# A change to a kernel

A Trainium2 kernel in raw Bass. Each change is traced through the code before it is run; then its result is given, and at the end why.

## The inputs

From the reference program:

~~~python
kernel_name = 'mk_flamingo_gated_d4_seqx_r8_ae5a50'
~~~

The reference program's inputs, by name, type and shape:

~~~text
x: float32 [4, 256, 128]
ctx_1024: float32 [4, 256, 128]
mask_BxS2_ff1: float32 [4, 256]
mask_BxS2_ik0: int32 [4, 256]
g_xattn: float32 [4]
g_ffn: float32 [4]
L0_xattn_Wq: float32 [128, 128]
L0_xattn_bq: float32 [128]
L0_xattn_Wk: float32 [128, 128]
L0_xattn_bk: float32 [128]
L0_xattn_Wv: float32 [128, 128]
L0_xattn_bv: float32 [128]
L0_xattn_Er: float32 [256, 8]
L0_ffn_Wr: float32 [128, 8]
L0_ffn_br: float32 [8]
L0_ffn_W1: float32 [8, 128, 512]
L0_ffn_b1: float32 [8, 512]
L0_ffn_W2: float32 [8, 128, 512]
L0_ffn_b2: float32 [8, 512]
L0_ffn_W3: float32 [8, 512, 128]
L0_ffn_b3: float32 [8, 128]
L1_xattn_Wq: float32 [128, 128]
L1_xattn_bq: float32 [128]
L1_xattn_Wk: float32 [128, 128]
L1_xattn_bk: float32 [128]
L1_xattn_Wv: float32 [128, 128]
L1_xattn_bv: float32 [128]
L1_ffn_clip_x: float32 [1]
L1_ffn_clip_down: float32 [1]
L1_ffn_w_gate: float32 [352, 128]
L1_ffn_w_up: float32 [352, 128]
L1_ffn_w_down: float32 [128, 352]
L2_xattn_WQ: float32 [128, 128]
L2_xattn_WK: float32 [128, 128]
L2_xattn_WV: float32 [128, 128]
L2_xattn_WO: float32 [128, 128]
L2_ffn_W1: float32 [8, 128, 256]
L2_ffn_b1: float32 [8, 256]
L2_ffn_W2: float32 [8, 256, 128]
L2_ffn_b2: float32 [8, 128]
L2_ffn_Wg: float32 [128, 8]
L2_ffn_bg: float32 [8]
L3_xattn_gamma_x: float32 [128]
L3_xattn_beta_x: float32 [128]
L3_xattn_gamma_l: float32 [128]
L3_xattn_beta_l: float32 [128]
L3_xattn_Wq: float32 [128, 512]
L3_xattn_Wkv: float32 [128, 1024]
L3_xattn_Wo: float32 [512, 128]
L3_ffn_gate_w: float32 [128, 8]
L3_ffn_Wu: float32 [8, 128, 32]
L3_ffn_Wv: float32 [8, 128, 32]
L3_ffn_Wo: float32 [8, 32, 128]
~~~

## The kernel

This version passes the check below. Parts that the changes do not touch are left out, as marked.

~~~python
from contextlib import ExitStack
import concourse.bass as bass
import numpy as np
from concourse import mybir
F32 = mybir.dt.float32
BF16 = mybir.dt.bfloat16
F32R = mybir.dt.float32r
U32 = mybir.dt.uint32
I32 = mybir.dt.int32
ALU = mybir.AluOpType
ACT = mybir.ActivationFunctionType
AX = mybir.AxisListType
P = 128
NB, S, D = 4, 256, 128
NT = NB * S // P
TOK = NB * S
NH, DH = 16, 8
NPART = 3
# ... lines 19 to 21 left out
CI, NI = 88, 4
# ... lines 23 to 28 left out
TAKE_AT = {0: (12, 14, 14, 16), 2: (8, 9, 11, 12)}
JOBS = {0: 8, 2: 4}
TURN, WEIGH = 2, 3
WIDE = 96
NB8 = 16 * NH3 * (DH3 + 1) + WIDE - (DH3 + 1)
# ... lines 34 to 44 stand in the diff
UNITS3 = [(2 * b + s, 2 * c + k, 1, 512) for b in range(NB) for c in range(4) for s in range(2) for k in range(2)]
N8, N1, N3 = len(UNITS8), len(UNITS1), len(UNITS3)
BASE = {0: 0, 1: N8, 2: N8 + N1, 3: 2 * N8 + N1}
UNITS = {0: UNITS8, 1: UNITS1, 2: UNITS8, 3: UNITS3}
LAST = {k: [i for i, u in enumerate(v) if i + 1 == len(v) or v[i + 1][0] != u[0]] for k, v in UNITS.items()}
GROUPS = {0: 0, 1: 8, 2: 12, 3: 20}
COPIER = ["V"] * (2 * N8 + N1) + ["AV"[i % 2] for i in range(N3)]
# ... lines 52 to 55 left out
def _plan_misc():
    m = []
    def add(name, n, who):
        m.extend((f"{name}.{i}", who) for i in range(n))
# ... lines 60 to 67 stand in the diff
        if i in EXTRA:
            m.append((EXTRA[i], "V" if EXTRA[i][0] == "v" else "A"))
    add("ln1", 2, "A"); add("router0", 1, "V"); add("cwT0", 2, "A"); add("yT0", 2, "V")
    add("v2", 2, "A"); add("ln2", 2, "A"); add("q1", 2, "A"); add("mean", 2, "A")
    add("wgT", 1, "A"); add("wuT", 1, "A"); add("wdT", 1, "A"); add("wdrow", 1, "A"); add("ln3", 2, "A")
    add("lnc", 2, "A"); add("xmax", 1, "V"); add("hmax", 1, "V")
    add("ln4", 2, "A"); add("q2", 2, "A")
    add("oT2", 2, "A"); add("wo2", 2, "V")
    add("ln5", 2, "A"); add("router2", 1, "V"); add("cwT2", 2, "A"); add("yT2", 2, "V")
    m.extend((f"kc.{c}.{n}", "A") for c in range(4) for n in range(2))
    add("vc", NT, "A")
    add("ln8", 2, "V")
    for c in range(4):
        for n in range(2):
            m.append((f"kl.{c}.{n}", "A")); m.append((f"q3.{c}.{n}", "A"))
    for t in range(NT):
        m.append((f"vl.{t}", "AV"[t % 2]))
    for r in range(ROUNDS3 + TAIL3):
        for behind, names in ((0, "rb.0 rb.1"), (1, "wo3"), (3, "ln9"), (4, "router3 uv.0"), (5, "uv.1"), (8, "sT"),
                              (9, "y3")):
            b = _batch3(r, behind)
            for name in names.split() if b is not None else ():
                name, _, t = name.partition(".")
                m.append((f"{name}.{2 * b + int(t)}" if t else f"{name}.{b}", "A" if name in ("rb", "ln9", "sT") else "V"))
# ... lines 92 to 95 left out
def build(nc, I, out):
    with ExitStack() as ctx:
        def sb(name, shape, dt=F32):
            return ctx.enter_context(nc.sbuf_tensor(name, shape, dt))
        def sem(name):
            return ctx.enter_context(nc.semaphore(name))
        def dram(name, shape, dt):
            return nc.dram_tensor(name, shape, dt, kind="Internal").ap()
# ... lines 104 to 108 left out
        cnT = sb("cnT", [P, TOK])
        arenaA = sb("arenaA", [P, 16384])
        QS = arenaA[0:STACK, 0:8192].bitcast(BF16).rearrange("p (b h t) -> p b h t", b=NB, h=NH)
        KS = arenaA[0:STACK, 8192:16384].bitcast(BF16).rearrange("p (b h t) -> p b h t", b=NB, h=NH)
# ... lines 113 to 120 stand in the diff
            return nc.alloc_sbuf_tensor_at(name, shape, F32R, offset=at)
        wh = place("wh", at_b, [P, 2, 1536])
        wl = place("wl", at_b + 4 * 3072, [P, 2, 1536])
        hh = place("hh", at_b + 4 * 6144, [P, 2, 512])
        hl = place("hl", at_b + 4 * 7168, [P, 2, 512])
        k2f = ctxr[:].rearrange("p t d -> p (t d)")
        k2parts = arenaB[:, 6144:7680].bitcast(BF16).rearrange("p (a t) -> p a t", a=NPART)
        k1f = cnT
        hh_more, hl_more = place("hh_more", at_b + 4 * 512, [P, 2, 512]), place("hl_more", at_b + 4 * 2048, [P, 2, 512])
        h1 = arenaB[:, 0:4096].rearrange("p (c t) -> p c t", c=NI)
        h1q = arenaB[:, 4096:6144].bitcast(BF16).rearrange("p (c t) -> p c t", c=NI)
        VX = arenaB[:, 0:8320].rearrange("p (k h e) -> p k h e", k=16, h=NH3)
# ... lines 133 to 148 left out
        v9 = sb("v9", [P, NT * NH * (DH + 1) + WIDE])
        V9 = v9[:, 0:NT * NH * (DH + 1)].rearrange("p (t h e) -> p t h e", t=NT, h=NH)
        VA = sb("VA", [P, NT, D + 1])
        Sx = sb("Sx", [P, 2, 512])
# ... lines 153 to 158 stand in the diff
        erp = sb("erp", [STACK, NPART, S], BF16)
        erf = sb("erf", [STACK, S])
        ES = sb("ES", [STACK, S], BF16)
        mk2 = sb("mk2", [P, NT])
# ... lines 163 to 197 left out
        def arrives(name, tile, group):
            group = group or name
            if group not in group_sem:
                group_sem[group] = sem("ld_" + group)
# ... lines 202 to 225 left out
        wg = load("wg", [CI, NI, D], group="ffn1"); wu = load("wu", [CI, NI, D], group="ffn1")
        wd = load("wd", [D, NI * CI], group="ffn1")
        lnp = load("lnp", [D, 4], group="layer3small")
        wr3 = load("wr3", [D, E], group="layer3small")
        def load_late(name, at, n):
            return arrives(name, arenaA[:, 12288 + at:12288 + at + n], "layer3")
        wq3, wkv3 = load_late("wq3", 0, 512), load_late("wkv3", 512, 1024)
        wo3 = load_late("wo3", 2048, 512).rearrange("p (c d) -> p c d", c=4)
        wuv = load_late("wuv", 2560, 512)
        wf3 = load_late("wf3", 3072, 256).rearrange("p (c d) -> p c d", c=2)
        ps = ctx.enter_context(nc.psum_tensor("ps", [P, 8, 512], F32))
        SC = [ps[:, 0, :], ps[:, 1, :]]
# ... lines 238 to 244 stand in the diff
        ld_x0, ld_x, ld_ctx, ld_er, ld_mrow = (sem("ld_" + n) for n in ("x0", "x", "ctx", "er", "mrow"))
        ld_ctxT = [sem(f"ld_ctxT{n}") for n in range(2)]
        stats_ready, moments_ready, variance_ready = sem("stats_ready"), sem("moments_ready"), sem("variance_ready")
        rstd_ready, rows_normed, x_updated = sem("rstd_ready"), sem("rows_normed"), sem("x_updated")
        misc_ready, misc_emptied_v, misc_emptied_a = sem("misc_ready"), sem("misc_emptied_v"), sem("misc_emptied_a")
        v_step, g_step = sem("v_step"), sem("g_step")
        nbq_ready, gates_ready = sem("nbq_ready"), sem("gates_ready")
        sig_exp, pool_consts, rinv_ready = sem("sig_exp"), sem("pool_consts"), sem("rinv_ready")
        kparts_ready, qparts_ready = sem("kparts_ready"), sem("qparts_ready")
# ... lines 254 to 262 stand in the diff
        weights_scaled = sem("weights_scaled")
        xmax_ready, hmax_ready, xq_ready = sem("xmax_ready"), sem("hmax_ready"), sem("xq_ready")
        hscale_ready, hclipped = sem("hscale_ready"), sem("hclipped")
        hq_ready0, hq_ready1 = sem("hq_ready0"), sem("hq_ready1")
        l1_gate, l1_silu, l1_up, l1_hidden, l1_down = (sem("l1_" + n) for n in ("gate", "silu", "up", "hidden", "down"))
        router_in, router_exp, cw_ready = sem("router_in"), sem("router_exp"), sem("cw_ready")
        moe = {l: {n: sem(f"moe{l}_{n}") for n in ("gate", "act", "up", "mixed", "hi", "lo", "down", "raw0", "raw1",
                                                   "w_hi", "w_lo", "x_hi", "x_lo", "weighed", "summed")} for l in (0, 2)}
        cw_stored, cw_loaded = sem("cw_stored"), [sem(f"cw_loaded{e}") for e in range(E)]
        rope_in, rope_done, vones = sem("rope_in"), sem("rope_done"), sem("vones")
        swapped = [sem(f"swapped{c}") for c in range(4)]
        heads_ready, pair_hi, pair_lo = sem("heads_ready"), sem("pair_hi"), sem("pair_lo")
        silu3, s3_ready, out_stored = sem("silu3"), sem("s3_ready"), sem("out_stored")
# ... lines 276 to 279 left out
        def emptied(eng, name):
            i = AT[name]
            eng.wait_ge(misc_emptied_v if MISC[i][1] == "V" else misc_emptied_a, EMPTIED[i])
        def filled(eng, name):
            eng.wait_ge(misc_ready, AT[name] + 1)
            return MB[AT[name] % 2]
        def copied(eng, u):
            eng.wait_ge(probsT_copied[COPIER[u]], sum(c == COPIER[u] for c in COPIER[:u + 1]))
        def rows_of(b):
            return slice(S * b, S * b + S)
# ... lines 290 to 296 left out
        def experts_taken(layer, j):
            at, first = TAKE_AT[layer][0:2], TAKE_AT[layer][2:4]
            return [(e, n) for e in range(E) for n in range(2) if j == (JOBS[layer] * e + at[n] if e else first[n])]
# ... lines 300 to 311 left out
        def _(sp):
            def fetch(name, ap):
                sp.dma_start(loads[name][0][:], ap).then_inc(loads[name][1], 16)
            xd, rows = I["x"].rearrange("(t p) d -> p t d", p=P), slice(2, NT)
            sp.dma_start(x[:, 0:2, :], xd[:, 0:2, :]).then_inc(ld_x0, 16)
            fetch("front", I["front"])
            sp.dma_start(x[:, rows, :], xd[:, rows, :]).then_inc(ld_x, 16)
            sp.dma_start(ctxT[:, 0:512], I["ctxT"][:, 0:512]).then_inc(ld_ctxT[0], 16)
            sp.dma_start(erf[:], I["er72"]).then_inc(ld_er, 16)
            sp.dma_start(ctxT[:, 512:1024], I["ctxT"][:, 512:1024]).then_inc(ld_ctxT[1], 16)
# ... lines 322 to 324 left out
            def store_queries(n, b):
                sp.wait_ge(qparts_ready, NPART * (NB * n + b + 1))
                sp.dma_start(qpd[n, b].rearrange("a d h t -> (d h) a t"), qparts[:, :, rows_of(b)]) \
                    .then_inc(qp_stored[b], 16)
            def store_keys(n, b):
                sp.wait_ge(kparts_ready, 2 * n + b // 2 + 1)
                for a in range(NPART):
                    sp.dma_start(kpd[n, b, :, a], (k2parts if n else kparts)[:, a, rows_of(b)]) \
                        .then_inc(kp_stored[b], 16)
            def stack_queries(n, b):
                sp.wait_ge(qp_stored[b], 16 * (n + 1))
                src = bass.AP(qpd.tensor, qpd[n, b].offset, [[NH * S, NPART * DH], [0, NPART], [1, NH * S]])
                sp.dma_start(QS[:, b].rearrange("p h t -> p (h t)"), src).then_inc(qs_loaded[b], 16)
            def stack_keys(n, b):
                sp.wait_ge(kp_stored[b], 16 * NPART * (n + 1))
                for a in range(NPART):
                    src = bass.AP(kpd.tensor, kpd[n, b].offset, [[NH * S, NPART * DH], [1, NH * S]])
                    sp.dma_start(KS[NPART * DH * a:NPART * DH * (a + 1), b].rearrange("p h t -> p (h t)"), src) \
                        .then_inc(ks_loaded[b], 16)
            def experts(layer, e):
                m, s = moe[layer], e % 2
                if e >= 2:
                    sp.wait_ge(m["w_lo"], PIECES[layer] * (e - 1))
                if layer == 0:
                    sp.dma_start(ring[:, s, 0:512], I["f1"][e]).then_inc(m[f"raw{s}"], 16)
                    sp.dma_start(ring[:, s, 512:1024], I["f2"][e]).then_inc(m[f"raw{s}"], 16)
                    sp.dma_start(ring[:, s, 1024:1536].rearrange("p (c d) -> p c d", c=4),
                                 I["f3"][e].rearrange("(c p) d -> p c d", p=P)).then_inc(m[f"raw{s}"], 16)
                else:
                    sp.dma_start(ring[:, s, 0:256], I["g1"][e]).then_inc(m[f"raw{s}"], 16)
                    sp.dma_start(ring[:, s, 256:512].rearrange("p (c d) -> p c d", c=2),
                                 I["g2"][e].rearrange("(c p) d -> p c d", p=P)).then_inc(m[f"raw{s}"], 16)
            def store_coefficients(i, layer):
                emptied(sp, f"cwT{layer}.1")
                sp.dma_start(cwd[i], cwT[:]).then_inc(cw_stored, 16)
                sp.wait_ge(cw_stored, 16 * (i + 1))
            def spread_coefficients(i, e):
                if e < E:
                    sp.dma_start(cwB[:, e, :], cwd[i, e].partition_broadcast(P)).then_inc(cw_loaded[e], 16)
# ... lines 364 to 406 stand in the diff
                fetch(n, I[n])
            for n in ("br0", "br2"):
                fetch(n, I[n].partition_broadcast(P))
            experts(0, 1)
            for b in range(NB):
                store_keys(1, b)
            for n in ("wq1", "wq2", "wv2", "wo2", "maski", "wr2", "gb1", "gb2"):
                fetch(n, I[n])
            sp.dma_start(ctxr[:], I["ctx"].rearrange("(t p) d -> p t d", p=P)).then_inc(ld_ctx, 16)
# ... lines 416 to 418 left out
            sp.wait_ge(scores_ready, N8)
            for b in range(NB):
                stack_keys(1, b)
# ... lines 422 to 427 left out
            sp.wait_ge(moe[0]["up"], JOBS[0] * E)
            sp.dma_start(closed, I["mrow"].partition_broadcast(P)).then_inc(ld_mrow, 16)
            for b in range(NB + 1):
                if b < NB:
                    store_queries(1, b)
                if b >= 1:
                    stack_queries(1, b - 1)
            experts(2, 0)
            experts(2, 1)
            sp.wait_ge(scores_ready, BASE[3])
# ... lines 438 to 448 left out
            for c in range(4):
                emptied(sp, f"kc.{c}.1")
                for p in range(0, P, HALF):
                    q = p + HALF if p % DH3 == 0 else p - HALF
                    sp.dma_start(k_swapped(c)[p:p + HALF], KT3[q:q + HALF, c, :, 0:S]).then_inc(swapped[c], 16)
            for b in range(NB):
                emptied(sp, f"y3.{b}")
                sp.dma_start(out[rows_of(b), :].rearrange("(t p) d -> p t d", p=P), x[:, 2 * b:2 * b + 2, :]) \
                    .then_inc(out_stored, 16)
            sp.wait_ge(out_stored, 16 * NB)
        @block.gpsimd
        def _(pool):
# ... lines 461 to 473 left out
            def rsqrt(n):
                for f in range(2):
                    s = slice(4 * f, 4 * f + 4)
                    pool.wait_ge(variance_ready, variance_step(n, f))
                    nc.gpsimd.tensor_tensor(rstd[:, s], veps[:, s], mhalf[:, s], ALU.pow).then_inc(rstd_ready, 1)
            def split_keys(name, i, part):
                k, parts = (k2f, k2parts) if name == "k2" else (kf, kparts)
                s = slice(512 * (i % 2), 512 * (i % 2) + 512)
                pool.wait_ge(keys_rounded, 2 * i + 1 + part)
                if part == 0:
                    emptied(pool, f"{name}.{i % 2}")
                    nc.gpsimd.tensor_tensor(k[:, s], k[:, s], parts[:, 0, s], ALU.subtract).then_inc(keys_left, 1)
                else:
                    nc.gpsimd.tensor_tensor(parts[:, 2, s], k[:, s], parts[:, 1, s], ALU.subtract).then_inc(kparts_ready, 1)
            pool.wait_ge(pool_consts, 1)
            for b in range(NB):
# ... lines 490 to 502 stand in the diff
            def split_piece(layer, e, k):
                m, s, a = moe[layer], e % 2, PIECE * k
                pool.wait_ge(m["w_hi"], PIECES[layer] * e + k + 1)
                nc.gpsimd.tensor_tensor(wl[:, s, a:a + PIECE], ring[:, s, a:a + PIECE],
# ... lines 507 to 513 left out
            def add_expert(layer, e, n):
                m, half = moe[layer], xnT[:, 512 * n:512 * n + 512]
                pool.wait_ge(m["weighed"], 2 * (e - 1) + n + 1)
                pool.wait_ge(m["summed"], 2 * (e - 1) + n + 1)
                nc.gpsimd.tensor_tensor(half, half, Sx[:, n, :], ALU.add).then_inc(m["summed"], 1)
            pool.wait_ge(pool_consts, 8)
            exponentials(0)
            for k in range(PIECES[0]):
                split_piece(0, 1, k)
            for e in range(E):
# ... lines 524 to 530 stand in the diff
            for n in (3, 4, 5, 6):
                rsqrt(n)
            m = moe[2]
            for k in range(PIECES[2]):
                split_piece(2, 0, k)
# ... lines 536 to 546 left out
            nc.gpsimd.memset(arenaB[:, 16 * NH3 * (DH3 + 1):], 0.0).then_inc(vones, 1)
# ... lines 548 to 553 left out
            def root(b):
                c = slice(2 * b, 2 * b + 2)
                pool.wait_ge(variance_ready, variance_step(9, 0) + b)
                nc.gpsimd.tensor_tensor(rstd[:, c], veps[:, c], mhalf[:, c], ALU.pow).then_inc(rstd_ready, 1)
            def expert_rows(t):
                b, s = t // 2, rows_of(t % 2)
                pool.wait_ge(cw_ready, 2 + b + 1)
                if b >= 1:
                    filled(pool, f"sT.{b - 1}")
                emptied(pool, f"uv.{t}")
# ... lines 564 to 580 left out
        def _(act):
            def take(name, dst, func=ACT.Copy, **kw):
                bank = filled(act, name)
                nc.scalar.activation(dst, bank, func, **kw).then_inc(misc_emptied_a, 1)
            def load_table(func):
                nc.scalar.activation(small[:, 60:61], ones[:, 0:1], func)
            def halves(name, dst, func=ACT.Copy, **kw):
# ... lines 588 to 596 stand in the diff
                act.wait_ge(min_ready, u + 1)
                if u >= 2:
                    act.wait_ge(probsT_ready, u - 1)
                for k in range(g):
# ... lines 601 to 603 left out
            def copy_probs(layer, i):
                u = BASE[layer] + i
                if COPIER[u] == "A":
# ... lines 607 to 609 left out
                    nc.scalar.activation(PT[:, u % 2, :], TP[u % 2], ACT.Copy).then_inc(probsT_copied["A"], 1)
            def round_chunk(g):
                if g >= 2:
                    act.wait_ge(scores_ready, BASE[3] + 4 * (g - 1))
                for hi, _, raw in chunk(g):
                    nc.scalar.activation(hi, raw, ACT.Copy).then_inc(pair_hi, 1)
            def latent_exps(u):
                i = u - BASE[3]
                b, j = i // 16, i % 4 // 2 * NH3 + i % 16 // 4 * 2 + i % 2
                act.wait_ge(min_ready, u + 1)
# ... lines 620 to 624 left out
            def latent_copy(u):
                act.wait_ge(probsT_ready, u + 1)
                act.wait_ge(pv_done, u - 3)
                nc.scalar.activation(turned_probs(u), TP[u % 2], ACT.Copy).then_inc(probsT_copied["A"], 1)
            def finished_batch(r):
                b = _batch3(r, 0)
                if b is not None:
                    if b >= 1:
                        act.wait_ge(s3_ready, 2 * b)
                    for s in range(2):
                        take(f"rb.{2 * b + s}", spread[:, s, :])
                b = _batch3(r, 8)
                if b is not None:
                    if b >= 1:
                        filled(act, f"y3.{b - 1}")
                    take(f"sT.{b}", Sx[:, 1, :])
                b = _batch3(r, 4)
                if b is not None:
                    bank = filled(act, f"ln9.{b}")
                    nc.scalar.activation(xnT[:, rows_of(b)], bank[:, 0:S], ACT.Copy).then_inc(misc_emptied_a, 1)
                for k in range(2):
                    b = _batch3(r, 5 + k)
                    if b is not None:
                        act.wait_ge(out_read, GROUPS[3] + b + 1)
                        bank = filled(act, f"uv.{2 * b + k}")
# ... lines 650 to 652 left out
                if b is not None:
                    act.wait_ge(router_in, 2 + b + 1)
                    c = slice(2 * b, 2 * b + 2)
# ... lines 656 to 667 left out
            def first_turned(b):
                bank = filled(act, f"ln0.{b}")
                nc.scalar.activation(xnT[:, rows_of(b)], bank[:, 0:S], ACT.Copy).then_inc(misc_emptied_a, 1)
            def first_queries(b):
                bank = filled(act, f"q0.{b}")
                nc.scalar.activation(qf[:, rows_of(b)], bank[:, 0:S], ACT.Identity, bias=nbq0, scale=-SLICE8) \
                    .then_inc(misc_emptied_a, 1)
            def other_keys(i):
# ... lines 676 to 688 left out
                if name in ("k1.0", "k1.1"):
                    n = int(name[-1])
                    loaded(act, "b1")
                    take(name, k1f[:, 512 * n:512 * n + 512], ACT.Identity, bias=b1[:, 1:2])
            def attention(layer):
                for i in range(len(UNITS[layer]) + WEIGH + 2):
                    if layer == 0 and i + LEAD < N8:
                        rel(i + LEAD)
# ... lines 697 to 702 left out
            def round_piece(layer, e, k):
# ... lines 704 to 710 left out
                nc.scalar.activation(wh[:, s, a:a + PIECE], ring[:, s, a:a + PIECE], ACT.Copy).then_inc(m["w_hi"], 1)
            def next_piece(layer, j):
                e, k = j // JOBS[layer], j % JOBS[layer]
                if e + 1 < E and k in PIECE_AT[layer]:
                    round_piece(layer, e + 1, PIECE_AT[layer].index(k))
            def round_rows(layer):
                emptied(act, f"ln{5 if layer else 1}.1")
                nc.scalar.activation(xh[:], xnT[:], ACT.Copy).then_inc(moe[layer]["x_hi"], 1)
            def take_coefficients(layer, j):
                n = j - COEF_AT[layer] - 1
                if n in (0, 1):
                    bank = filled(act, f"cwT{layer}.{n}")
                    nc.scalar.activation(cwT[:, 512 * n:512 * n + 512], bank[0:E, :], ACT.Copy).then_inc(misc_emptied_a, 1)
            def experts0():
                m = moe[0]
                for j in range(E * 8 + 1):
                    if j < E * 8:
# ... lines 728 to 731 left out
                        nc.scalar.activation(sg[:, j % 2, :], SC[j % 2], ACT.Silu, bias=hb1[:, e, c:c + 1]) \
# ... lines 733 to 736 left out
                    if j >= 1:
# ... lines 738 to 740 left out
                        nc.scalar.activation(hh[:, (j - 1) % 2, :], PR[:, (j - 1) % 2, :], ACT.Copy) \
# ... lines 742 to 744 left out
            def experts2():
                m = moe[2]
                for j in range(E * 4 + 1):
# ... lines 748 to 754 left out
                    if j >= 1:
                        hi, _, rows = hidden2(j - 1)
# ... lines 757 to 759 left out
                        nc.scalar.activation(hi, rows, ACT.Copy).then_inc(m["hi"], 1)
                    take_coefficients(2, j)
                    next_piece(2, j)
            def keys(name, k, parts, i, **kw):
                s = slice(512 * (i % 2), 512 * (i % 2) + 512)
                bank = filled(act, f"{name}.{i % 2}")
                nc.scalar.activation(parts[:, 0, s], bank, ACT.Identity, **kw).then_inc(keys_rounded, 1)
                nc.scalar.activation(k[:, s], bank, ACT.Identity, **kw).then_inc(misc_emptied_a, 1)
            def keys_part1(k, parts, i):
                s = slice(512 * (i % 2), 512 * (i % 2) + 512)
# ... lines 770 to 774 left out
            first_turned(0)
            act.wait_ge(nbq_ready, 1)
            first_queries(0)
            keys("k0", kf, kparts, 0, bias=b0[:, 1:2])
# ... lines 779 to 791 stand in the diff
                round_piece(0, 0, k)
            halves("ln1", xnT)
            round_rows(0)
            loaded(act, "hb1")
            experts0()
            for n in range(2):
                bank = filled(act, f"v2.{n}")
                for k in range(4):
                    ins = nc.scalar.activation(V9[:, 4 * n + k, :, 0:DH],
                                               bank[:, 128 * k:128 * k + 128].rearrange("p (h e) -> p h e", h=NH),
                                               ACT.Copy)
                ins.then_inc(misc_emptied_a, 1)
# ... lines 804 to 808 left out
            for n in range(2):
                bank = filled(act, f"mean.{n}")
                nc.scalar.activation(mean[:, 2 * n:2 * n + 2, :, :],
                                     bank[:, 0:2 * 144].rearrange("p (b h e) -> p b h e", b=2, h=NH), ACT.Copy,
                                     scale=1.0 / S).then_inc(misc_emptied_a, 1)
            for name, dst in (("wgT.0", wgT), ("wuT.0", wuT)):
                bank = filled(act, name)
                nc.scalar.activation(dst[:], bank[:, 0:NI * CI], ACT.Copy).then_inc(misc_emptied_a, 1)
            bank = filled(act, "wdT.0")
            nc.scalar.activation(wdT[:], bank[0:CI, :].rearrange("p (c d) -> p c d", c=NI), ACT.Copy) \
                .then_inc(misc_emptied_a, 1)
            bank = filled(act, "wdrow.0")
            nc.scalar.activation(wdrow[:], bank[:, 0:D], ACT.Copy).then_inc(misc_emptied_a, 1)
# ... lines 822 to 825 left out
            for j in range(2 * NI):
# ... lines 827 to 831 left out
                nc.scalar.activation(sg[0:CI, j % 2, :], SC[j % 2][0:CI, :], ACT.Silu,
# ... lines 833 to 848 left out
            for c in range(4):
                for n in range(2):
                    bank = filled(act, f"kc.{c}.{n}")
                    nc.scalar.activation(KT3[:, c, 2 * n:2 * n + 2, 0:S], bank.rearrange("p (b t) -> p b t", b=2),
                                         ACT.Copy).then_inc(misc_emptied_a, 1)
            act.wait_ge(vones, 2)
            def values(kind):
                for t in range(0, NT, 1 if kind == "vc" else 2):
                    k = 4 * (t // 2) + 2 * (kind == "vl") + t % 2
                    bank = filled(act, f"{kind}.{t}")
                    nc.scalar.activation(VX[:, k, :, 0:DH3], bank.rearrange("p (h e) -> p h e", h=NH3),
                                         ACT.Copy).then_inc(misc_emptied_a, 1)
            values("vc")
            for c in range(4):
                for n in range(2):
                    bank = filled(act, f"kl.{c}.{n}")
                    nc.scalar.activation(KT3[:, c, 2 * n:2 * n + 2, S:2 * S], bank.rearrange("p (b t) -> p b t", b=2),
                                         ACT.Copy).then_inc(misc_emptied_a, 1)
                    take(f"q3.{c}.{n}", QT3[:, c, 512 * n:512 * n + 512], scale=-float(DH3) ** -0.5)
# ... lines 868 to 870 left out
            emptied(act, "q3.3.1")
# ... lines 872 to 874 left out
        def _(dve):
# ... lines 876 to 880 left out
            def moments(n, src, tiles, k=None):
                for t in tiles:
                    if k is not None and k > 0:
                        dve.wait_ge(x_updated, NT * (k - 1) + t + 1)
                    nc.vector.bn_stats(st[:, t, :], src[:, t, :]).then_inc(stats_ready, 1)
# ... lines 886 to 892 left out
            def norm_rows(n, src, k=None, dst=None):
                for f in range(2):
                    moments(n, src, range(4 * f, 4 * f + 4), k)
                for t in range(NT):
                    if t % 4 == 0:
                        dve.wait_ge(rstd_ready, variance_step(n, t // 4))
                    nc.vector.tensor_scalar((dst or xn)[:, t, :], src[:, t, :], mv[:, t, 0:1], rstd[:, t:t + 1],
# ... lines 900 to 918 left out
            def everywhere(dst, src, name, ready):
                emptied(dve, "wdrow.0")
                nc.vector.tensor_scalar(diag[:], ident[:], src, None, ALU.mult).then_inc(ready, 1)
                bank = filled(dve, name)
                nc.vector.tensor_reduce(dst, bank[:, 0:P], AX.X, ALU.max).then_inc(misc_emptied_v, 1)
                emptied(dve, name)
            def take_rows(name, dst, add):
                bank = filled(dve, name)
                v = bank.rearrange("p (t e) -> p t e", t=4)
                nc.vector.tensor_tensor(dst, v, add, ALU.add).then_inc(misc_emptied_v, 1)
            def values8(name, bias, halves=(0, 1)):
                for n in halves:
                    bank = filled(dve, f"{name}.{n}")
                    for k in range(4):
                        dst = V9[:, 4 * n + k, :, 0:DH]
                        v = bank[:, 128 * k:128 * k + 128].rearrange("p (h e) -> p h e", h=NH)
                        if bias is None:
                            ins = nc.vector.tensor_copy(dst, v)
                        else:
                            ins = nc.vector.tensor_tensor(dst, v, bias[:].rearrange("p (h e) -> p h e", h=NH), ALU.add)
                    ins.then_inc(misc_emptied_v, 1)
            def split_queries(name, b, per=1):
# ... lines 941 to 943 left out
                emptied(dve, f"{name}.{b // per}")
# ... lines 945 to 952 left out
            def minima(layer, i):
                t, _, g, w = UNITS[layer][i]
                u = BASE[layer] + i
                dve.wait_ge(scores_ready, u + 1)
                if u >= 2:
                    dve.wait_ge(probs_ready, u - 1)
                if layer == 0:
# ... lines 960 to 966 stand in the diff
                        Sx[:, u % 2, k * w:(k + 1) * w], SC[u % 2][:, k * w:(k + 1) * w], added,
                        1.0, 3e38, ALU.add, ALU.min,
                        smin[:, u % 2, k:k + 1])
                ins.then_inc(min_ready, 1)
            def copy_probs(layer, i):
                u = BASE[layer] + i
                if COPIER[u] == "V":
# ... lines 974 to 976 left out
                    nc.vector.tensor_copy(PT[:, u % 2, :], TP[u % 2]).then_inc(probsT_copied["V"], 1)
            def finish(layer, k):
# ... lines 979 to 981 left out
                if layer in (0, 2):
# ... lines 983 to 992 left out
                    else:
                        m = mean[:, k // 2, :, 0:DH]
                        yv = y.rearrange("p (h e) -> p h e", h=NH)
                        d = sg[:, 1, 0:D]
# ... lines 997 to 999 left out
                elif layer == 1:
# ... lines 1001 to 1008 left out
            def other_values(i):
                if EXTRA.get(i - 2) in ("q0.2", "q0.3"):
                    split_queries("q0", int(EXTRA[i - 2][-1]))
                if EXTRA.get(i - 1) == "v0.1":
                    values8("v0", bv0, (1,))
# ... lines 1014 to 1017 left out
            def attention(layer):
                n = len(UNITS[layer])
                for i in range(n + WEIGH + 2):
# ... lines 1021 to 1026 left out
                    if i - WEIGH in LAST[layer]:
                        finish(layer, LAST[layer].index(i - WEIGH))
            def latent_minimum(u):
                dve.wait_ge(scores_ready, u + 1)
                dve.wait_ge(probs_ready, u - 1)
                nc.vector.tensor_reduce(smin[:, u % 2, 0:1], SC[u % 2], AX.X, ALU.min).then_inc(min_ready, 1)
            def latent_copy(u):
                dve.wait_ge(probsT_ready, u + 1)
                dve.wait_ge(pv_done, u - 3)
                nc.vector.tensor_copy(turned_probs(u), TP[u % 2]).then_inc(probsT_copied["V"], 1)
            def finished_batch(r):
                b = _batch3(r, -1)
                if b is not None:
                    dve.wait_ge(probs_ready, BASE[3] + 16 * (b + 1))
                    if b >= 1:
                        filled(dve, f"rb.{2 * b - 1}")
                    nc.vector.reciprocal(rinv3[:, b % 2, :], sums3[:, b % 2, :]).then_inc(rinv_ready, 1)
                b = _batch3(r, 0)
                if b is not None:
                    dve.wait_ge(pv_done, BASE[3] + 16 * (b + 1))
                    if b >= 1:
                        filled(dve, f"wo3.{b - 1}")
                    for s in range(2):
                        emptied(dve, f"rb.{2 * b + s}")
                        ins = nc.vector.tensor_tensor(sg[:, s, :], OB[s], spread[:, s, :], ALU.mult)
                    ins.then_inc(out_read, 1)
                b = _batch3(r, 2)
                if b is not None:
                    rows = x[:, 2 * b:2 * b + 2, :].rearrange("p t d -> p (t d)")
                    nc.vector.scalar_tensor_tensor(rows, filled(dve, f"wo3.{b}")[:, 0:S], tg[:, 3:4], rows,
                                                   ALU.mult, ALU.add).then_inc(misc_emptied_v, 1)
                    emptied(dve, f"wo3.{b}")
# ... lines 1059 to 1067 left out
                if b is not None:
                    rows = x[:, 2 * b:2 * b + 2, :].rearrange("p t d -> p (t d)")
                    nc.vector.scalar_tensor_tensor(rows, filled(dve, f"y3.{b}")[:, 0:S], tg[:, 7:8], rows,
# ... lines 1071 to 1087 left out
            def latent_router(b):
                c = slice(2 * b, 2 * b + 2)
                bank = filled(dve, f"router3.{b}")
                nc.vector.tensor_copy(lg[:, c, :], bank[:, 0:2 * E].rearrange("p (t e) -> p t e", t=2)) \
                    .then_inc(misc_emptied_v, 1)
                emptied(dve, f"router3.{b}")
# ... lines 1094 to 1104 left out
            def latent_gate(t):
                b, s = t // 2, rows_of(t % 2)
                bank = filled(dve, f"uv.{t}")
# ... lines 1108 to 1114 left out
            def latent_coefficients(b):
                c = slice(2 * b, 2 * b + 2)
# ... lines 1117 to 1132 left out
            def choose_experts(n, name, bias):
                bank = filled(dve, name)
# ... lines 1135 to 1146 left out
            def index_experts(n, half):
                for t in range(4 * half, 4 * half + 4):
                    ins = nc.vector.max_index(lix[:, t, :], lmx[:, t, :], lg[:, t, :])
                link(ins)
                if half == 1:
# ... lines 1152 to 1171 left out
            def route(layer, name, bias, j):
# ... lines 1173 to 1175 left out
                step = ROUTE_AT[layer].index(j)
# ... lines 1177 to 1201 left out
            def experts0():
                m = moe[0]
                for j in range(E * 8 + 9):
                    if j < E * 8:
# ... lines 1206 to 1211 left out
                        nc.vector.scalar_tensor_tensor(PR[:, j % 2, :], TP[j % 2], hb2[:, e, c:c + 1], sg[:, j % 2, :],
# ... lines 1213 to 1224 left out
            def experts2():
                m = moe[2]
                for j in range(E * 4 + 9):
                    if 1 <= j <= E * 4:
                        hi, lo, rows = hidden2(j - 1)
# ... lines 1230 to 1232 left out
                        nc.vector.tensor_tensor(lo, rows, hi.bitcast(F32), ALU.subtract).then_inc(m["lo"], 1)
                    route(2, "router2.0", br2, j)
                    weigh_expert(2, j)
            def add_half(name, n, gate):
                rows = x[:, 4 * n:4 * n + 4, :].rearrange("p t d -> p (t d)")
                nc.vector.scalar_tensor_tensor(rows, filled(dve, name), tg[:, gate:gate + 1], rows, ALU.mult, ALU.add) \
# ... lines 1239 to 1335 left out
            for j in range(2 * NI):
# ... lines 1337 to 1339 left out
                nc.vector.scalar_tensor_tensor(h1[0:CI, c, 512 * n:512 * n + 512], TP[j % 2][0:CI, :], fu[:, c:c + 1],
                                               sg[0:CI, j % 2, :], ALU.mult, ALU.mult).then_inc(l1_hidden, 1)
# ... lines 1342 to 1359 left out
            for n in range(2):
# ... lines 1361 to 1364 left out
                rows = x[:, 4 * n:4 * n + 4, :]
                nc.vector.scalar_tensor_tensor(rows, y, fac, rows, ALU.mult, ALU.add).then_inc(x_updated, 4)
# ... lines 1367 to 1404 left out
        def _(pe):
# ... lines 1406 to 1418 left out
            def rows(name, xT, w):
# ... lines 1420 to 1444 left out
            def rel(r):
                t, h, g, w = UNITS8[r]
                if h == 0 and t % 2 == 0:
                    pe.wait_ge(qs_loaded[t // 2], 16)
                bank = room(f"qer.{r}")
                for k in range(g):
                    ins = nc.tensor.matmul(bank[:, k * w:(k + 1) * w], QS[:, t // 2, h + k, t % 2 * P:t % 2 * P + P],
                                           ES[:, S - w:S], start=True, stop=True)
                ins.then_inc(misc_ready, 1)
            def scores(layer, i):
# ... lines 1455 to 1460 left out
                if u >= 2:
                    pe.wait_ge(min_ready, u - 1)
# ... lines 1463 to 1467 left out
                elif layer == 1:
# ... lines 1469 to 1480 left out
            def weigh(layer, i):
# ... lines 1482 to 1489 left out
                for k in range(4):
# ... lines 1491 to 1496 left out
                    elif layer == 1:
# ... lines 1498 to 1501 left out
            def attention(layer):
                n = len(UNITS[layer])
                for i in range(n + WEIGH + 2):
                    if layer == 0 and i + LEAD < N8:
                        rel(i + LEAD)
# ... lines 1507 to 1514 left out
            def latent_scores(r):
                g, s = r // 2, r % 2
                (k_hi, k_lo, _), (q_hi, q_lo, _) = chunk(g)
                rows, q = (slice(0, DH3), slice(DH3, P)), slice(P * s, P * s + P)
                pe.wait_ge(pair_lo, 2 * g + 2)
                for step, (lhs, rhs) in enumerate(((q_hi, k_hi), (q_hi, k_lo), (q_lo, k_hi))):
                    for k in range(2):
# ... lines 1522 to 1524 left out
                        ins = nc.tensor.matmul(SC[u % 2], lhs[rows[k], q], rhs[rows[k], :],
# ... lines 1526 to 1553 left out
            def finished_batch(r):
                b = _batch3(r, 1)
                if b is not None:
                    bank = room(f"wo3.{b}")
                    pe.wait_ge(out_read, GROUPS[3] + b + 1)
                    for s in range(2):
                        for c in range(4):
                            ins = nc.tensor.matmul(bank[:, P * s:P * s + P], sg[:, s, P * c:P * c + P], wo3[:, c, :],
# ... lines 1562 to 1571 left out
                if b is not None:
                    bank = room(f"router3.{b}")
                    emptied(pe, f"ln9.{b}")
# ... lines 1575 to 1594 left out
                if b is not None:
                    bank = room(f"y3.{b}")
                    emptied(pe, f"sT.{b}")
# ... lines 1598 to 1629 left out
            def three(out, w, at, xs_hi, xs_lo, start, stop):
                nc.tensor.matmul(out, wh[:, w, at:at + P], xs_hi, start=start, stop=False)
                nc.tensor.matmul(out, wh[:, w, at:at + P], xs_lo, start=False, stop=False)
                return nc.tensor.matmul(out, wl[:, w, at:at + P], xs_hi, start=False, stop=stop)
            def experts(layer, nch, b):
# ... lines 1635 to 1637 left out
                for j in range(nj + 3):
# ... lines 1639 to 1652 left out
                    if j >= 3:
# ... lines 1654 to 1663 left out
                        if i % per == 0 and e == (1 if layer == 0 else 2):
                            emptied(pe, f"cwT{layer}.1")
# ... lines 1666 to 1698 left out
            def first_queries(b):
                bank = room(f"q0.{b}")
                emptied(pe, f"ln0.{b}")
                nc.tensor.matmul(bank[:, 0:S], wq0, xnT[:, rows_of(b)], start=True, stop=True).then_inc(misc_ready, 1)
            def other_projection(i):
# ... lines 1704 to 1706 left out
                elif name == "q0":
                    first_queries(n)
                elif name == "k0":
                    keys_half("k0", wk0, n)
                else:
                    w = {"k2": wk2, "k1": wk1, "v1": wv1, "v0": wv0}[name]
# ... lines 1713 to 1717 left out
            first_turned(0)
            first_queries(0)
            keys_half("k0", wk0, 0)
            first_turned(1)
# ... lines 1722 to 1733 stand in the diff
            turn_rows(1, "ln1", between=3, behind=4)
            turned("ln1")
            loaded(pe, "wr0", "hb3")
            logits("router0.0", wr0)
            experts(0, 4, hb3)
            loaded(pe, "wv2", "wq1")
            rows("v2", ctxT, wv2[:])
# ... lines 1741 to 1744 left out
            for n in range(2):
                emptied(pe, f"q1.{n}")
# ... lines 1747 to 1755 left out
            for name, w, k in (("wgT.0", wg, 1), ("wuT.0", wu, 2)):
# ... lines 1757 to 1763 left out
            for c in range(NI):
                ins = nc.tensor.transpose(bank[0:CI, P * c:P * c + P], wd[:, CI * c:CI * c + CI], ident[:])
# ... lines 1766 to 1812 left out
            rows("wo2", xnT, wo2[:])
# ... lines 1814 to 1830 left out
            for n in range(2):
                emptied(pe, f"ln8.{n}")
# ... lines 1833 to 1847 left out
            for n in ("q3.3.1", "vl.6", "vl.7"):
                emptied(pe, n)
            latent_attention()
def _constants():
    half = DH3 // 2
# ... lines 1853 to 1863 left out
def _lay_out(a):
# ... lines 1865 to 1868 left out
    lay = {
# ... lines 1870 to 1889 left out
        "wg": g["L1_ffn_w_gate"].reshape(NI, CI, D).transpose(1, 0, 2),
        "wu": g["L1_ffn_w_up"].reshape(NI, CI, D).transpose(1, 0, 2), "wd": g["L1_ffn_w_down"],
# ... lines 1892 to 1911 left out
~~~

## The check

Each version is built for the chip and then run in the instruction-level simulator with its race detector on. The run must end, and the outputs must be finite and agree with the reference within bounds. A version can fail by a data race, a semaphore race, a deadlock, NaN or inf, wrong values, a read of memory that it has not written, or a refusal by the build. The simulator fills memory that was never written with NaN and refuses most reads of bytes that still belong to an earlier tile.

## Change 1, to the kernel above

~~~diff
--- before.py
+++ after.py
@@ -34,11 +34,11 @@
 BIG = 1e30
 ROUND = 1.5 * 2.0 ** 23
 QMAX = 127.0
-LEAD, LAG = 7, 2
+LEAD = 8
 EXTRA = {1: "ln0.2", 3: "q0.2", 4: "k0.1", 6: "ln0.3", 8: "q0.3", 9: "v0.1", 13: "k2.0", 19: "k2.1", 23: "k1.0", 25: "k1.1",
          28: "v1.0", 31: "v1.1"}
 LEFT_AT = {7: ("k0", 1, 0), 11: ("k0", 1, 1), 16: ("k2", 2, 0), 20: ("k2", 2, 1), 22: ("k2", 3, 0), 26: ("k2", 3, 1)}
-STAGE, SKEW = 4, 8
+STAGE, SKEW, ROWS = 6, 8, 64
 SLICE8 = float(DH) ** -0.5
 UNITS8 = [(t, h, (4, 2)[t % 2], (128, 256)[t % 2]) for t in range(NT) for h in range(0, NH, (4, 2)[t % 2])]
 UNITS1 = [(2 * b, 0, 2, 256) for b in range(NB)]
@@ -60,8 +60,8 @@
     def first(b):
         m.extend(((f"ln0.{b}", "A"), (f"q0.{b}", "A")))
     first(0); m.append(("k0.0", "A")); first(1)
-    add("qer", STAGE + 1, "A")
-    m.extend((("v0.0", "V"), ("qer.5", "A"), ("qer.6", "A")))
+    add("qer", 5, "A")
+    m.extend((("v0.0", "V"), ("qer.5", "A"), ("qer.6", "A"), ("qer.7", "A")))
     for i in range(N8):
         if i + LEAD < N8:
             m.append((f"qer.{i + LEAD}", "A"))
@@ -113,8 +113,8 @@
         KT3 = arenaA[:, 0:8192].rearrange("p (c b k) -> p c b k", c=4, b=NB)
         QT3 = arenaA[:, 8192:8192 + 4096].rearrange("p (c t) -> p c t", c=4)
         arenaB = sb("arenaB", [P, NB8])
-        stage = arenaB[:, 0:STAGE * 512].rearrange("p (n w) -> p n w", n=STAGE)
-        skewed = arenaB[:, STAGE * 512:(STAGE + SKEW) * 512].rearrange("p (n w) -> p n w", n=SKEW)
+        stage4 = arenaB[:, 0:4 * 512].rearrange("p (n w) -> p n w", n=4)
+        skewed = arenaB[:, 4 * 512:(4 + SKEW) * 512].rearrange("p (n w) -> p n w", n=SKEW)
         cwB = arenaA[:, 0:8192].rearrange("p (e t) -> p e t", e=E)
         at_b = nc.sbuf_base - NB8 * 4
         def place(name, at, shape):
@@ -153,6 +153,7 @@
         PR = sb("PR", [P, 2, 512])
         PT = sb("PT", [P, 2, 512])
         sg = sb("sg", [P, 2, 512])
+        stages = (stage4[:, 0:2, :], stage4[:, 2:4, :], sg)
         sums3, rinv3 = sb("sums3", [P, 2, 2 * NH3]), sb("rinv3", [P, 2, 2 * NH3])
         xq = sb("xq", [P, TOK], BF16)
         ones = sb("ones", [P, P])
@@ -238,7 +239,7 @@
         TP = [ps[:, 2, :], ps[:, 3, :]]
         OB = [ps[:, 4, :], ps[:, 5, :]]
         MB = [ps[:, 6, :], ps[:, 7, :]]
-        relpos = dram("relpos", (N8, P, 512), F32)
+        relpos = dram("relpos", (N8 // 2, 2, 2, ROWS, 512), F32)
         qpd = dram("qpd", (2, NB, NPART, DH, NH, S), BF16)
         kpd = dram("kpd", (2, NB, DH, NPART, NH, S), BF16)
         cwd = dram("cwd", (2, E, TOK), F32)
@@ -254,9 +255,9 @@
         keys_rounded, keys_left, es_ready = sem("keys_rounded"), sem("keys_left"), sem("es_ready")
         kp_stored, qp_stored, ks_loaded, qs_loaded = ([sem(f"{n}{b}") for b in range(NB)] for n in
                                                       ("kp_stored", "qp_stored", "ks_loaded", "qs_loaded"))
-        rel_stored = [sem(f"rel_stored{i}") for i in range(STAGE)]
-        rel_loaded = [sem(f"rel_loaded{i}") for i in range(SKEW)]
-        rel_masked = sem("rel_masked")
+        rel_stored = [sem(f"rel_stored{i}") for i in range(STAGE // 2)]
+        rel_loaded = [sem(f"rel_loaded{i}") for i in range(SKEW // 2)]
+        rel_masked, rel_cleared = sem("rel_masked"), sem("rel_cleared")
         scores_ready, min_ready, probs_ready = sem("scores_ready"), sem("min_ready"), sem("probs_ready")
         probsT_ready, pv_done, out_read = sem("probsT_ready"), sem("pv_done"), sem("out_read")
         probsT_copied = {"V": sem("probsT_copied_v"), "A": sem("probsT_copied_a")}
@@ -364,43 +365,47 @@
             store_queries(0, 0)
             stack_queries(0, 0)
             store_keys(0, 0)
-            def store_rel(r):
-                emptied(sp, f"qer.{r}")
-                sp.dma_start(relpos[r], stage[:, r % STAGE, :]).then_inc(rel_stored[r % STAGE], 16)
-            def load_rel(r):
-                w = UNITS8[r][3]
-                sp.wait_ge(rel_stored[r % STAGE], 16 * (r // STAGE + 1))
-                if r >= SKEW:
-                    sp.wait_ge(min_ready, r - SKEW + 1)
-                src = bass.AP(relpos.tensor, relpos[r].offset + P - 1, [[512 - 1, P], [w, 512 // w], [1, w]])
-                sp.dma_start(skewed[:, r % SKEW, :].rearrange("p (g w) -> p g w", w=w), src) \
-                    .then_inc(rel_loaded[r % SKEW], 16)
-            for r in range(N8 + LAG):
-                if r < N8:
-                    store_rel(r)
-                if r == 1:
+            def halves_of(q):
+                g, w = UNITS8[2 * q][2:]
+                return ((0, g, g * (w - ROWS)), (1, g, g * w))
+            def store_rel(q, half, g, n):
+                rows, to = slice(ROWS * half, ROWS * half + ROWS), relpos[q, half]
+                dst = bass.AP(relpos.tensor, to.offset, [[n, ROWS], [ROWS * n, 2], [1, n]])
+                sp.dma_start(dst, stages[q % 3][rows, :, 512 - n:512]).then_inc(rel_stored[q % 3], 16)
+            def load_rel(q, half, g, n):
+                rows, at = slice(ROWS * half, ROWS * half + ROWS), 2 * q % SKEW
+                src = bass.AP(relpos.tensor, relpos[q, half].offset + (ROWS - 1) * g, [[n - g, ROWS], [ROWS * n, 2], [1, n]])
+                sp.dma_start(skewed[rows, at:at + 2, 0:n], src).then_inc(rel_loaded[q % (SKEW // 2)], 16)
+            for q in range(N8 // 2 + 1):
+                if q < N8 // 2:
+                    emptied(sp, f"qer.{2 * q + 1}")
+                    for half in halves_of(q):
+                        store_rel(q, *half)
+                if q == 0:
                     stack_keys(0, 0)
-                if 1 <= r <= STAGE:
-                    load_rel(r - 1)
-                elif r >= STAGE + LAG:
-                    load_rel(r - LAG)
-                if r in (3, 13, 18):
-                    store_queries(0, (3, 13, 18).index(r) + 1)
-                if r in (6, 16, 20):
-                    stack_queries(0, (6, 16, 20).index(r) + 1)
-                if r in (4, 21, 22):
-                    store_keys(0, (4, 21, 22).index(r) + 1)
-                if r in (8, 24, 27):
-                    stack_keys(0, (8, 24, 27).index(r) + 1)
-                if r == 12:
+                if q >= 1:
+                    sp.wait_ge(rel_stored[(q - 1) % 3], 32 * ((q - 1) // 3 + 1))
+                    if q > SKEW // 2:
+                        sp.wait_ge(min_ready, 2 * q - SKEW)
+                    for half in halves_of(q - 1):
+                        load_rel(q - 1, *half)
+                if q in (1, 7, 9):
+                    store_queries(0, (1, 7, 9).index(q) + 1)
+                if q in (3, 8, 10):
+                    stack_queries(0, (3, 8, 10).index(q) + 1)
+                if q in (2, 11, 12):
+                    store_keys(0, (2, 11, 12).index(q) + 1)
+                if q in (4, 12, 14):
+                    stack_keys(0, (4, 12, 14).index(q) + 1)
+                if q == 6:
                     for n in ("wk2", "wk1", "wv1"):
                         fetch(n, I[n])
-                if r == 23:
+                if q == 13:
                     for n in ("b1", "maskf"):
                         fetch(n, I[n])
                     fetch("bv1", I["bv1"].partition_broadcast(P))
-                if r in (29, 30, 31):
-                    for n in (("wg",), ("wu",), ("wd",))[r - 29]:
+                if q in (15, 16, 17):
+                    for n in (("wg",), ("wu",), ("wd",))[q - 15]:
                         fetch(n, I[n])
             experts(0, 0)
             for n in ("iota", "wr0", "hb1", "hb2", "hb3"):
@@ -490,13 +495,16 @@
                 c = slice(2 * b, 2 * b + 2)
                 pool.wait_ge(variance_ready, b + 1)
                 nc.gpsimd.tensor_tensor(rstd[:, c], veps[:, c], mhalf[:, c], ALU.pow).then_inc(rstd_ready, 1)
+            nc.gpsimd.memset(skewed[0:ROWS, 0:4, 256:512], 0.0).then_inc(rel_cleared, 1)
+            nc.gpsimd.memset(skewed[0:ROWS, 4:8, 384:512], 0.0).then_inc(rel_cleared, 1)
             for part in range(2):
                 split_keys("k0", 0, part)
+            pool.wait_ge(rel_cleared, 2)
             for r in range(N8):
-                w = UNITS8[r][3]
-                pool.wait_ge(rel_loaded[r % SKEW], 16 * (r // SKEW + 1))
-                v = skewed[:, r % SKEW, :].rearrange("p (g w) -> p g w", w=w)[:, :, w - P:w]
-                nc.gpsimd.affine_select(out=v, in_=v, pattern=[[0, 512 // w], [-1, P]], compare_op=ALU.is_ge,
+                g = UNITS8[r][2]
+                pool.wait_ge(rel_loaded[r // 2 % (SKEW // 2)], 32 * (r // SKEW + 1))
+                v = skewed[:, r % SKEW, 512 - g * P:512].rearrange("p (c g) -> p c g", g=g)
+                nc.gpsimd.affine_select(out=v, in_=v, pattern=[[-1, P], [0, g]], compare_op=ALU.is_ge,
                                         fill=BIG, base=0, channel_multiplier=1).then_inc(rel_masked, 1)
                 if r in LEFT_AT:
                     split_keys(*LEFT_AT[r])
@@ -524,7 +532,7 @@
                 if e + 2 < E:
                     for k in range(PIECES[0]):
                         split_piece(0, e + 2, k)
-                        if e == 5 and k == 1:
+                        if e == 5 and k == 3:
                             rsqrt(2)
                 for n in range(2 if 0 < e < E - 1 else 0):
                     add_expert(0, e, n)
@@ -588,9 +596,12 @@
                 for n in range(2):
                     take(f"{name}.{n}", dst[:, 512 * n:512 * n + 512], func, **kw)
             def rel(r):
-                if r >= STAGE:
-                    act.wait_ge(rel_stored[r % STAGE], 16 * (r // STAGE))
-                take(f"qer.{r}", stage[:, r % STAGE, :])
+                q, g = r // 2, UNITS8[r][2]
+                if q >= 3:
+                    act.wait_ge(rel_stored[q % 3], 32 * (q // 3))
+                bank = filled(act, f"qer.{r}")
+                nc.scalar.activation(stages[q % 3][:, r % 2, :].rearrange("p (c g) -> p c g", g=g),
+                                     bank.rearrange("p (g c) -> p c g", g=g), ACT.Copy).then_inc(misc_emptied_a, 1)
             def exps(layer, i):
                 _, _, g, w = UNITS[layer][i]
                 u = BASE[layer] + i
@@ -779,13 +790,14 @@
             first_turned(1)
             first_queries(1)
             keys_part1(kf, kparts, 0)
-            for r in range(STAGE + 1):
+            for r in range(5):
                 rel(r)
             loaded(act, "gates", "clips")
             nc.scalar.activation(tg[:], gates[:], ACT.Tanh).then_inc(gates_ready, 1)
             nc.scalar.activation(sg2, clips[:], ACT.Exp, scale=-1.0).then_inc(sig_exp, 1)
             rel(5)
             rel(6)
+            rel(7)
             act.wait_ge(pool_consts, 7)
             attention(0)
             for k in range(PIECES[0]):
@@ -960,7 +972,7 @@
                     dve.wait_ge(rel_masked, i + 1)
                 for k in range(g):
                     if layer == 0:
-                        added = skewed[:, i % SKEW, k * w:(k + 1) * w]
+                        added = skewed[:, i % SKEW, :].rearrange("p (c g) -> p g c", g=g)[:, k, :]
                     else:
                         added = closed[:, i * S:(i + 1) * S] if layer == 1 else maskf[:, S - w:S]
                     ins = nc.vector.tensor_tensor_reduce(
@@ -1722,12 +1734,13 @@
             first_queries(1)
             keep_busy(8, SC[0])
             pe.wait_ge(es_ready, 1)
-            for r in range(STAGE + 1):
+            for r in range(5):
                 rel(r)
             loaded(pe, "wv0")
             value_rows("v0", wv0[:], 0)
             rel(5)
             rel(6)
+            rel(7)
             pe.wait_ge(pool_consts, 7)
             attention(0)
             keep_busy(18, SC[0])
~~~

### Trace

1. Hunks in order.
   - Constants: LEAD 7→8, LAG dropped, STAGE 6, ROWS 64.
   - `_plan_misc`: five qer, v0.0, then qer.5 to qer.7.
   - Views: `stage4` (arenaB 0:2048) and `skewed` (2048:6144).
   - `stages` adds `sg` as a third pair buffer.
   - `relpos` is reshaped to (24,2,2,64,512).
   - Semaphores: rel_stored ×3, rel_loaded ×4, new rel_cleared.
   - SP: paired stores and loads in partition halves, with other transfers re-timed.
   - Pool: two memsets, a wait, a new mask view, and rsqrt(2) moved from k 1 to k 3.
   - ACT `rel`: writes (c g) order; ACT and PE issue rel(7) early.
   - DVE: `added` becomes a strided view.

2. Units. Each even t gives 4 units (g=4, w=128) and each odd t gives 8 (g=2, w=256), so N8 = 4·12 = 48 and there are 24 pairs. Group boundaries are 4, 12, 16, 24 and so on, all even, so both units of a pair share g and w. `halves_of(q)` reading only `UNITS8[2 * q][2:]` is sound.

3. Skew arithmetic. The old load gave skewed[p, k, c] = stage[p, k, c+127-p]. The new ACT copy puts bank[k·w+c] at c·g+k.
   - Half 1: n=512, all columns stored. Row r'=p-64 is read at 63g + r'(n-g) + j, which is row r', column c+63-r' = c+127-p. This agrees.
   - Half 0: n = g(w-64), stored columns begin at c=64, so the read is 64+c+63-p = c+127-p. This agrees.
   - The largest offset is 63g + 63(n-g) + n-1 = 64n-1, inside one unit's stored 64n. The second unit adds 64n. The total 128n is at most 65536, the size of `relpos[q, half]`. Nothing unwritten in DRAM is read.

4. Are unloaded SBUF columns read? Half 0 loads c ≤ w-65 for p ≤ 63. For g=4 columns 256:512 stay unloaded; for g=2, 384:512.
   - Units 0-3 use slots 0-3 with g=4, and the memset covers 256:512 there.
   - Units 4-7 use slots 4-7 with g=2, and the memset covers 384:512.
   - Units 8-11 reuse slots 0-3 with g=2; units 12-15 reuse slots 4-7 with g=4, leaving finite old data.
   - The mask takes the last g·128 columns, c'=c-(w-128), and keeps p-c' ≥ 0. An unloaded column has c' ≥ 64 > p, so it becomes BIG. This closes on both coverage and value.

5. Memset against DMA. The first loads of slots 0-3 touch 0:256 on the cleared partitions and of slots 4-7 touch 0:384, disjoint from the memsets. The load of q'=4 (slots 0-1, 0:384) overlaps, but SP at q=5 waits `min_ready` ≥ 2. DVE gets there through `rel_masked`, which follows `pool.wait_ge(rel_cleared, 2)`. That wait also orders the Pool memset before the Pool mask, as the Trainium skill's GPSIMD page asks where different Q7 cores are involved.

6. Slot reuse. Load q' is issued at q=q'+1 after `min_ready` ≥ 2q'-6, covering previous occupants 2q'-8 and 2q'-7. For q'=3 (q=4) there is no wait and no previous occupant in slots 6 and 7. The last, q'=23, waits for 40, so units 38 and 39 are done. This closes.

7. Semaphore totals. Two DMAs of 16 make 32.
   - `rel_stored[q%3]`: ACT waits 32·(q//3); at q=3 that is 32, the full count of store 0. Store 3 cannot start before ACT finishes rel(7), so no later DMA fills the count. SP's wait for q-1 is also a full count.
   - `rel_loaded[q%4]`: Pool waits 32·(r//8+1). Load q+4 needs min_ready past both units of q, hence both Pool waits are past. r=47: 32·6=192, and slot 3 takes q=3,7,…,23, six loads. This agrees.

8. `sg` as stage q%3=2. First written at rel(4), last for q=23.
   - ACT's later Silu write in experts0 follows exps of units 46 and 47, which wait `min_ready`, behind mask, load and `rel_stored` of store 23. This orders it.
   - Does another layer-0 step use sg? The printed use `d = sg[:, 1, 0:D]` sits in a branch with `mean`, filled after experts0; the rest of `finish` is left out. The place where `sg2` is defined is left out too. No printed line conflicts.
   - arenaB stage4 slots are reused by `wh` in `round_piece(0, 0, k)` after ACT's attention(0), behind the same chain.

9. Bank order. The plan is qer.0-4, v0.0, qer.5, 6, 7, then qer.(i+8) at i. PE and ACT both run rel 0-4, rel 5-7, then rel(i+LEAD) in attention. PE puts value_rows between them, matching v0.0. Counts stay at 48.

10. Deadlock through SP.
   - rel(6) and rel(7) need store 0, which needs qer.1.
   - rel(8) at i=0 needs store 1, after qer.3.
   - In general rel(i+8) needs store (i+8)//2-3, which SP reaches with min_ready of about i-8 behind it. Slack remains.
   - rel(12) at i=4 needs qs_loaded[1]: stack at q=3, behind qer.7. rel(24) at i=16: stack at q=8, behind qer.17 (i=9). rel(36) at i=28: q=10, qer.21 (i=13).
   - store_queries(0,2) at q=7 needs DVE i=5, whose units were loaded by q=3. For b=3 at q=9, the split at DVE i=10 needs load 4, issued at q=5.
   - store_keys(0,2) at q=11 needs Pool's part 1 at r=11, so load 5, issued at q=6.
   - Keys for units 24 and 36 come at q=12 (qer.25, i=17) and q=14 (qer.29, i=21).
   - wk2 at q=6 (qer.13, i=5) precedes k2.0 at i=13; b1 and bv1 at q=13 (i=19) precede 23 and 28. No cycle is found.

11. Legality. ACT reads a strided fp32 PSUM bank and writes SBUF, which its page allows. Pool touches only SBUF. `added` has shape [P, w] as before. The SBUF partition halves start at 0 and 64 in dim 0. No tensor is added, so SBUF does not grow; semaphores fall by four net.

12. rsqrt(2) at k==3. It is reached only if PIECES[0] ≥ 4, and that constant is left out. A piece width dividing both 1536 and 512 into at most 8 jobs is 256 (six pieces) or 512 (three). With three, rsqrt(2) would never run. With six, it only runs later, and the DVE consumer's place is left out. The printed lines do not decide it.

13. Forecast: the riskiest new access is the partial load with never-loaded columns. It is closed by the two memsets, `pool.wait_ge(rel_cleared, 2)` and the mask. The address algebra, counts and SP ordering all agree. What remains is the unseen piece count (hang) and unseen uses of sg (race). No printed line shows a fault, so a pass is expected.

Verdict before the run: it passes the check (chance of passing: 76 in 100).

### Result

The version passed the check. It also gave the right result on a Trainium2 chip.

## Why change 1 passed

A near version read memory that it had not written, or went out of bounds:

~~~text
RuntimeError: Attempt to read data for sbuf tensor arenaB (id: 13) accessed memory that's partially uninitialized
~~~

From that version to this one:

~~~diff
--- before.py
+++ after.py
@@ -258,5 +258,5 @@
         rel_stored = [sem(f"rel_stored{i}") for i in range(STAGE // 2)]
         rel_loaded = [sem(f"rel_loaded{i}") for i in range(SKEW // 2)]
-        rel_masked = sem("rel_masked")
+        rel_masked, rel_cleared = sem("rel_masked"), sem("rel_cleared")
         scores_ready, min_ready, probs_ready = sem("scores_ready"), sem("min_ready"), sem("probs_ready")
         probsT_ready, pv_done, out_read = sem("probsT_ready"), sem("pv_done"), sem("out_read")
@@ -496,6 +496,9 @@
                 pool.wait_ge(variance_ready, b + 1)
                 nc.gpsimd.tensor_tensor(rstd[:, c], veps[:, c], mhalf[:, c], ALU.pow).then_inc(rstd_ready, 1)
+            nc.gpsimd.memset(skewed[0:ROWS, 0:4, 256:512], 0.0).then_inc(rel_cleared, 1)
+            nc.gpsimd.memset(skewed[0:ROWS, 4:8, 384:512], 0.0).then_inc(rel_cleared, 1)
             for part in range(2):
                 split_keys("k0", 0, part)
+            pool.wait_ge(rel_cleared, 2)
             for r in range(N8):
                 g = UNITS8[r][2]
~~~

The weakest place is the half load. For partitions 0 to 63, `halves_of` gives n = `g * (w - ROWS)`: 256 of 512 columns for g = 4, 384 for g = 2. The mask then runs in place over `skewed[:, r % SKEW, 512 - g * P:512]`: columns 0:512 for g = 4, 256:512 for g = 2. It therefore reads 256:512 or 384:512 where no load has written.

The memset on slots `0:4` fills 256:512 (units 0 to 3, g = 4). The one on `4:8` fills 384:512 (units 4 to 7, g = 2). `pool.wait_ge(rel_cleared, 2)` puts both before the first mask. Later units find finite old bytes there. The values do not reach the result: these columns have c' ≥ 64 > p, so the mask writes `BIG`.

The near version lacks the memsets and the wait, and its run stopped on `arenaB`, "partially uninitialized". `skewed` is a view of `arenaB`, so the read is likely the `affine_select` of r = 0; the message does not name the instruction. The deciding rule is the checker's: an unwritten byte that `affine_select` reads is refused even if the result replaces it. No chip run of the near version is shown; by the code the select would overwrite those bytes.

The trace in hindsight. The forecast was right. Step 4 decided it: it derived the unloaded columns, matched each to a memset and showed that the mask makes them `BIG`. Step 5 added the ordering through `rel_cleared`.

Recounted: 48 units, 24 pairs, 64n-1 as the last offset inside one unit, `rel_loaded` 192 after six loads, and four semaphores fewer.

Step 8 left the unseen uses of `sg` open, and the simulator's race detector reported no race. Step 12 left the piece count open; the pass fits at least four pieces, since with three `rsqrt(2)` would never be issued. Step 10 rested partly on left-out loop bodies.

To carry over. When a load is narrowed to the part of a tile that survives a mask, check that the masking instruction's own input range was written beforehand in each slot's first use, with a wait between the fill and the mask. Masked-out bytes still count as read in this checker.
